# Layer norm, linear attention and routed low-rank gated feed-forward layer

A Trainium2 kernel in Tile, and a series of changes to it. Each change is traced through the code, then its result is given.

The kernel normalizes 16 token tiles, projects keys, accumulates key products per batch in PSUM and routes tokens to experts, then computes queries and the gated feed-forward units with seven block products where a plain scheme takes eight. Gated features and attended queries go to DRAM tiles. They are read back, and a last loop of four `emit_unit` calls combines seven products per unit into `out`. The tensor engine multiplies into PSUM banks, the vector and scalar engines evacuate them, the vector and GPSIMD engines combine the results, and DMAs move data. `manual_schedule` keeps the code's order on the four compute engines, and the framework derives waits and slot releases from the accesses to each tile.

## The inputs

The reference program's inputs, by name, type and shape:

~~~text
L0_attn_x: float32 [2, 1024, 512]
L0_attn_wq: float32 [512, 512]
L0_attn_bq: float32 [512]
L0_attn_wk: float32 [512, 512]
L0_attn_bk: float32 [512]
L0_attn_wv: float32 [512, 512]
L0_attn_bv: float32 [512]
L0_attn_wo: float32 [512, 512]
L0_attn_bo: float32 [512]
L0_ffn_W_router: float32 [512, 8]
L0_ffn_W_gate: float32 [512, 1376]
L0_ffn_W_up: float32 [512, 1376]
L0_ffn_W_down: float32 [1376, 512]
L0_ffn_sA_gate: float32 [512, 8]
L0_ffn_sB_gate: float32 [8, 1376]
L0_ffn_sA_up: float32 [512, 8]
L0_ffn_sB_up: float32 [8, 1376]
L0_ffn_sA_down: float32 [1376, 8]
L0_ffn_sB_down: float32 [8, 512]
L0_ffn_A_gate: float32 [8, 512, 8]
L0_ffn_B_gate: float32 [8, 8, 1376]
L0_ffn_A_up: float32 [8, 512, 8]
L0_ffn_B_up: float32 [8, 8, 1376]
L0_ffn_A_down: float32 [8, 1376, 8]
L0_ffn_B_down: float32 [8, 8, 512]
L0_ffn_expert_bias: float32 [8]
~~~

## The kernel

This version passes the check below.

~~~python
from contextlib import ExitStack
import concourse.bass as bass
import concourse.tile as tile
from concourse import mybir
from concourse.bass import ts
from concourse.masks import make_identity
from concourse._compat import with_exitstack
F32 = mybir.dt.float32
AF = mybir.ActivationFunctionType
ALU = mybir.AluOpType
AX = mybir.AxisListType
P = 128
N_HEADS = 16
TOP_K = 2
LN_EPS = 1e-5
DIV_EPS = 1e-8
@with_exitstack
def layer_kernel(
    ctx: ExitStack,
    tc: tile.TileContext,
    x: bass.AP,
    wqT: bass.AP,
    wkT: bass.AP,
    wvT: bass.AP,
    woT: bass.AP,
    bq: bass.AP,
    bk: bass.AP,
    bv: bass.AP,
    w_router: bass.AP,
    ebias: bass.AP,
    w_gate: bass.AP,
    w_up: bass.AP,
    w_down: bass.AP,
    a_gate: bass.AP,
    b_gate: bass.AP,
    a_up: bass.AP,
    b_up: bass.AP,
    a_down: bass.AP,
    b_down: bass.AP,
    out: bass.AP,
):
    nc = tc.nc
    PSUM = bass.MemoryType.PSUM
    DRAM = bass.MemoryType.DRAM
    EN = mybir.EngineType
    ctx.enter_context(tc.manual_schedule(engines={EN.PE, EN.DVE, EN.Activation, EN.Pool}))
    NT, D = x.shape
    DFF = w_gate.shape[1]
    E = w_router.shape[1]
    LR = a_gate.shape[1]
    RANK = LR // (E + 1)
    ER = E * RANK
    SCALE = 1.0 / RANK
    DK = D // N_HEADS
    HPC = P // DK
    NC = D // P
    NTILE = NT // P
    TB = 512
    TPB = TB // P
    NBATCH = 2
    TPBATCH = NTILE // NBATCH
    BT = NT // NBATCH
    FULL = DFF // P
    NP = FULL // 2
    REST = DFF - FULL * P
    RC = slice(FULL * P, DFF)
    SG = P // 32
    HD = D // 2
    UT = TB // 2
    NQ = UT // P
    NPQ = NC // 2
    def by_chunk(w):
        return w.rearrange("(c p) n -> p c n", p=P)
    def pool(stack, name, bufs=1, **k):
        return stack.enter_context(tc.tile_pool(name=name, bufs=bufs, reuse_waits="tile", **k))
    const = pool(ctx, "const")
    dram = ctx.enter_context(tc.tile_pool(name="dram", bufs=1, space=DRAM))
    slots = pool(ctx, "slots")
    def slot(k, shape, name):
        return slots.tile([P, *shape], F32, tag=f"s{k}", name=name)
    h_dram = [[dram.tile([2, P, 4, UT], F32, name=f"h_dram{b}_{j}") for j in range(NP)] for b in range(NBATCH)]
    r_dram = [dram.tile([2, REST, 2, UT], F32, name=f"r_dram{b}") for b in range(NBATCH)]
    q_dram = [[dram.tile([2, P, 4, UT], F32, name=f"q_dram{b}_{j}") for j in range(NPQ)] for b in range(NBATCH)]
    kvo_dram = [dram.tile([P, NC, D], F32, name=f"kvo_dram{b}") for b in range(NBATCH)]
    ffn_stack = ExitStack()
    ffn = pool(ffn_stack, "ffn")
    xnT = [[slot(2 * b + i, [2, BT], f"xnT{b}_{i}") for i in range(2)] for b in range(NBATCH)]
    def xt(b, c, cols):
        return xnT[b][c // 2][:, c % 2, cols]
    p2_stack = ExitStack()
    p2 = pool(p2_stack, "p2")
    p2w = pool(p2_stack, "p2w", bufs=2)
    p1_stack = ExitStack()
    p1 = pool(p1_stack, "p1", side="right")
    p1w = pool(p1_stack, "p1w", bufs=2, side="right")
    ident = const.tile([P, P], F32, name="ident")
    make_identity(nc, ident)
    x_sb = {}
    x_ring = slot(9, [4, D], "x_ring")
    def load_x(i):
        x_sb[i] = x_ring[:, i % 4, :]
        nc.sync.dma_start(out=x_sb[i], in_=x[ts(i, P), :])
    wk_sb = p1.tile([P, NC, D + E], F32, name="wk_sb")
    load_x(0)
    load_x(1)
    nc.scalar.dma_start(out=wk_sb[:, :, D:], in_=by_chunk(w_router))
    bk_sb = p1.tile([P, D], F32, name="bk_sb")
    nc.scalar.dma_start(out=bk_sb, in_=bk.partition_broadcast(P))
    for c in range(NC):
        nc.sync.dma_start(out=wk_sb[:, c, 0:D], in_=wkT[ts(c, P), :])
    load_x(2)
    load_x(3)
    a_in = p1.tile([P, NC, 2, LR], F32, name="a_in")
    for i, a in enumerate((a_gate, a_up)):
        nc.sync.dma_start(out=a_in[:, :, i, :], in_=by_chunk(a))
    ad_sb = const.tile([P, FULL + 1, LR], F32, name="ad_sb")
    nc.sync.dma_start(out=ad_sb[:, 0:FULL, :], in_=by_chunk(a_down[0 : FULL * P, :]))
    nc.sync.dma_start(out=ad_sb[0:REST, FULL, :], in_=a_down[RC, :])
    eb_sb = p2.tile([P, E], F32, name="eb_sb")
    nc.sync.dma_start(out=eb_sb, in_=ebias.partition_broadcast(P))
    bv_sb = p1.tile([P, NC], F32, name="bv_sb")
    with nc.allow_non_contiguous_dma("one column for each chunk"):
        nc.sync.dma_start(out=bv_sb, in_=bv.rearrange("(c p) -> p c", p=P))
    bq_sb = p2.tile([P, NC], F32, name="bq_sb")
    nc.sync.dma_start(out=bq_sb, in_=bq)
    n_sa = 2 * NC + FULL + 1
    n_sat = (n_sa + SG - 1) // SG
    sat = const.tile([P, n_sat, P], F32, name="sat")
    sa = p2.tile([P, n_sat * SG, 32], F32, name="sa")
    ones = p1.tile([P, P], F32, name="ones")
    nc.gpsimd.memset(ones, 1.0)
    ksd = []
    for b in range(NBATCH):
        t = p2.tile([P, 2, NC, 32], F32, name=f"ksd{b}")
        nc.gpsimd.memset(t, 0.0)
        ksd.append(t)
    nc.gpsimd.memset(sa, 0.0)
    agu_sb = p2.tile([P, NC, 2 * ER], F32, name="agu_sb")
    def gather_factors():
        for i in range(2):
            nc.gpsimd.tensor_copy(sa[:, i * NC : (i + 1) * NC, 0:RANK], a_in[:, :, i, ER:LR])
            nc.gpsimd.tensor_copy(agu_sb[:, :, i * ER : (i + 1) * ER], a_in[:, :, i, 0:ER])
        nc.gpsimd.tensor_copy(sa[:, 2 * NC : 2 * NC + FULL, 0:RANK], ad_sb[:, 0:FULL, ER:LR])
        nc.gpsimd.tensor_copy(sa[0:REST, 2 * NC + FULL, 0:RANK], ad_sb[0:REST, FULL, ER:LR])
    before = p2.tile([P, E, E], F32, name="before")
    nc.gpsimd.memset(before, 0.0)
    for e in range(1, E):
        nc.gpsimd.memset(before[:, e, 0:e], 1.0)
    spread = p2.tile([P, 2, P], F32, name="spread")
    def make_spread():
        for c in range(SG):
            rows = slice(c * 32, (c + 1) * 32)
            for g in range(2):
                nc.gpsimd.tensor_copy(
                    spread[rows, g, :].rearrange("p (h k) -> p h k", k=DK),
                    ident[rows, :]
                    .rearrange("p (c h j) -> p c h j", h=HPC, j=32 // HPC)[:, c, :, 4 * g : 4 * g + 1]
                    .to_broadcast([32, HPC, DK]),
                )
    mv = p1.tile([P, NTILE, nc.vector.BN_AGGR_DIM], F32, name="mv")
    rstd = p1.tile([P, NTILE], F32, name="rstd")
    wT = [const.tile([P, BT], F32, name=f"wT{b}") for b in range(NBATCH)]
    psum1 = ExitStack()
    ps_kv_pool = pool(psum1, "ps_kv", space=PSUM)
    ps_pool = [pool(psum1, "ps1", bufs=4, space=PSUM)]
    def bank(name, shape=None):
        return ps_pool[0].tile(shape or [P, TB], F32, tag="ps", name=name)
    def moments(first, n):
        for i in range(first, first + n):
            st = p1w.tile([P, nc.vector.BN_STATS_DIM], F32, tag="st", name=f"st{i}")
            nc.vector.bn_stats(out=st, in_=x_sb[i])
            nc.vector.bn_aggr(out=mv[:, i, :], in_=st)
    def deviations(first, n):
        sl = slice(first, first + n)
        ve = p1w.tile([P, TPB], F32, tag="ve", name=f"ve{first}")[:, 0:n]
        nc.vector.tensor_scalar_add(ve, mv[:, sl, 1], LN_EPS)
        sd = p1w.tile([P, TPB], F32, tag="sd", name=f"sd{first}")[:, 0:n]
        nc.scalar.activation(sd, ve, AF.Sqrt)
        r0 = p1w.tile([P, TPB], F32, tag="r0", name=f"r0{first}")[:, 0:n]
        nc.vector.reciprocal(r0, sd)
        nt = p1w.tile([P, TPB], F32, tag="nt", name=f"nt{first}")[:, 0:n]
        nc.vector.tensor_mul(nt, r0, r0)
        nc.vector.tensor_mul(nt, nt, ve)
        nc.vector.tensor_scalar(nt, nt, -0.5, 1.5, ALU.mult, ALU.add)
        nc.vector.tensor_mul(rstd[:, sl], r0, nt)
    xns = {}
    def norm(i):
        xns[i] = p1w.tile([P, D], F32, tag="xn", name=f"xn{i}", bufs=4)
        nc.vector.tensor_scalar(
            xns[i], x_sb[i], mv[:, i, 0:1], rstd[:, i : i + 1], ALU.subtract, ALU.mult
        )
    def transpose_x(i):
        pt = bank(f"pt{i}", [P, NC, P])
        for c in range(NC):
            nc.tensor.transpose(pt[:, c, :], xns[i][:, ts(c, P)], ident)
        for k in range(2):
            nc.scalar.copy(xnT[i // TPBATCH][k][:, :, ts(i % TPBATCH, P)], pt[:, 2 * k : 2 * k + 2, :])
    lg = {}
    def project_k(i):
        cols = ts(i % TPBATCH, P)
        pk = [bank(f"pk{i}_{s}", [P, HD + s * E]) for s in range(2)]
        for c in range(NC):
            for s in range(2):
                nc.tensor.matmul(
                    pk[s], xt(i // TPBATCH, c, cols), wk_sb[:, c, s * HD : (s + 1) * HD + s * E],
                    start=(c == 0), stop=(c == NC - 1),
                )
        g, t = i // TPB, i % TPB
        if t == 0:
            lg[g] = p2.tile([P, TPB, E], F32, tag="lg", name=f"lg{g}", bufs=2)
        nc.scalar.copy(lg[g][:, t, :], pk[1][:, HD:])
        kt = p1w.tile([P, D], F32, tag="kt", name=f"kt{i}")
        for s in range(2):
            nc.vector.tensor_add(kt[:, ts(s, HD)], pk[s][:, 0:HD], bk_sb[:, ts(s, HD)])
        ek = p1w.tile([P, D], F32, tag="ek", name=f"ek{i}")
        nc.vector.tensor_scalar_min(ek, kt, 0.0)
        nc.scalar.activation(ek, ek, AF.Exp)
        return kt, ek
    def elu_k(kt, ek):
        nc.vector.scalar_tensor_tensor(kt, kt, 0.0, ek, ALU.max, ALU.add)
    def accumulate(i, pg, ksum, xn, kt):
        j = i % TPBATCH
        if j == 0:
            nc.gpsimd.tensor_copy(ksum, kt)
        else:
            nc.gpsimd.tensor_add(ksum, ksum, kt)
        for m in range(NC):
            nc.tensor.matmul(pg[m], xn[:, ts(m, P)], kt, start=(j == 0), stop=(j == TPBATCH - 1))
    class Finish:
        def __init__(self, b, pg, ksum):
            self.b, self.pg, self.ksum = b, pg, ksum
        def copies(self):
            self.gt = slot(7, [NC, D], f"gt{self.b}")
            for m in range(NC):
                nc.scalar.copy(self.gt[:, m, :], self.pg[m])
        def sums(self):
            pr = bank(f"pr{self.b}")
            nc.tensor.matmul(pr, ones, self.ksum, start=True, stop=True)
            self.ksr = p1.tile([P, D], F32, tag="ksr", name=f"ksr{self.b}")
            nc.scalar.copy(self.ksr, pr)
            pc = bank(f"pc{self.b}", [P, NC])
            for c in range(NC):
                nc.tensor.matmul(pc[:, c : c + 1], self.ksum[:, ts(c, P)], ones[:, 0:1], start=True, stop=True)
            for h in range(HPC):
                rows = slice(h * DK, (h + 1) * DK)
                for g in range(2):
                    nc.vector.tensor_copy(
                        ksd[self.b][rows, g, :, 8 * h + 4 * g : 8 * h + 4 * g + 4],
                        pc[rows, :].unsqueeze(2).to_broadcast([DK, NC, 4]),
                    )
        def values(self):
            self.kvd = p1.tile([P, NC, P], F32, tag="kvd", name=f"kvd{self.b}")
            nc.gpsimd.memset(self.kvd, 0.0)
            pv = bank(f"pv{self.b}", [P, NC, P])
            for c in range(NC):
                for m in range(NC):
                    nc.tensor.matmul(
                        pv[:, c, :], wv_sb[:, m, ts(c, P)], self.gt[:, m, ts(c, P)], start=(m == 0), stop=(m == NC - 1)
                    )
            for c in range(NC):
                for h in range(HPC):
                    rows = slice(h * DK, (h + 1) * DK)
                    at = slice(c * P + h * DK, c * P + (h + 1) * DK)
                    nc.vector.scalar_tensor_tensor(
                        self.kvd[rows, c, rows], self.ksr[rows, at], bv_sb[rows, c : c + 1], pv[rows, c, rows],
                        ALU.mult, ALU.add,
                    )
        def outputs(self):
            for c in range(NC):
                po = bank(f"pko{self.b}_{c}")
                nc.tensor.matmul(po, self.kvd[:, c, :], wo_sb[:, c, :], start=True, stop=True)
                nc.scalar.copy(self.gt[:, c, :], po)
            nc.sync.dma_start(out=kvo_dram[self.b], in_=self.gt)
    def shared_factors(i):
        pa = bank(f"psa{i}")
        nc.tensor.matmul(
            pa[:, 0:P], sa[:, i * SG : (i + 1) * SG, :].rearrange("p s r -> p (s r)"), ident, start=True, stop=True
        )
        nc.scalar.mul(sat[:, i, :], pa[:, 0:P], SCALE)
    def route(n):
        sc = p2.tile([P, TPB, E], F32, tag="sc", name=f"sc{n}")
        nc.scalar.activation(sc, lg[n], AF.Sigmoid)
        bi = p2.tile([P, TPB, E], F32, tag="bi", name=f"bi{n}")
        nc.vector.tensor_add(bi, sc, eb_sb.unsqueeze(1).to_broadcast([P, TPB, E]))
        sh = [P, TPB, E, E]
        bj = bi.unsqueeze(2).to_broadcast(sh)
        be = bi.unsqueeze(3).to_broadcast(sh)
        gt = p2.tile(sh, F32, tag="gt", name=f"gt{n}")
        nc.vector.tensor_tensor(gt, bj, be, ALU.is_gt)
        eq = p2.tile(sh, F32, tag="eq", name=f"eq{n}")
        nc.vector.tensor_tensor(eq, bj, be, ALU.is_equal)
        nc.vector.tensor_mul(eq, eq, before.unsqueeze(1).to_broadcast(sh))
        nc.vector.tensor_add(gt, gt, eq)
        rank = p2.tile([P, TPB, E], F32, tag="rank", name=f"rank{n}")
        nc.vector.tensor_reduce(rank, gt, AX.X, ALU.add)
        ws = p2.tile([P, TPB, E], F32, tag="ws", name=f"ws{n}")
        nc.vector.scalar_tensor_tensor(ws, rank, TOP_K - 0.5, sc, ALU.is_lt, ALU.mult)
        sm = p2.tile([P, TPB], F32, tag="sm", name=f"sm{n}")
        nc.vector.tensor_reduce(sm, ws, AX.X, ALU.add)
        nc.vector.tensor_scalar_add(sm, sm, DIV_EPS)
        nc.vector.reciprocal(sm, sm)
        nc.vector.tensor_scalar_mul(sm, sm, SCALE)
        nc.vector.tensor_mul(ws, ws, sm.unsqueeze(2).to_broadcast([P, TPB, E]))
        wx = p2.tile([P, TPB, 2, ER], F32, tag="wx", name=f"wx{n}")
        for t in range(TPB):
            nc.gpsimd.tensor_copy(
                wx[:, t, :, :].rearrange("p i (e r) -> p i e r", r=RANK),
                ws[:, t, :].unsqueeze(1).unsqueeze(3).to_broadcast([P, 2, E, RANK]),
            )
        return wx
    def weights_across(n, wx):
        pw = bank(f"pw{n}")
        for t in range(TPB):
            nc.tensor.transpose(pw[:, ts(t, P)], wx[:, t, :, :].rearrange("p i r -> p (i r)"), ident)
        nc.scalar.copy(wT[n // 2][:, ts(n % 2, TB)], pw)
    tsum = []
    def token_sums(b):
        b11, b12 = xnT[b][0][:, :, 0:TB], xnT[b][0][:, :, TB:BT]
        b21, b22 = xnT[b][1][:, :, 0:TB], xnT[b][1][:, :, TB:BT]
        ts_ = {1: b11, 2: b21, 3: b22}
        tsum.append(ts_)
        t12 = slot(10 if b == 0 else 9, [2, 2, TB], f"t12_{b}")
        ts_[5], ts_[6] = t12[:, 0], t12[:, 1]
        nc.gpsimd.tensor_sub(ts_[5], b12, b11)
        yield
        nc.gpsimd.tensor_sub(ts_[6], b22, ts_[5])
        yield
        t34 = slot(11, [2, 2, TB], "t34_0") if b == 0 else tsp.tile([P, 2, 2, TB], F32, tag="t2", name="t34_1")
        ts_[7], ts_[4] = t34[:, 0], t34[:, 1]
        nc.gpsimd.tensor_sub(ts_[7], b22, b12)
        yield
        nc.gpsimd.tensor_sub(ts_[4], b21, ts_[6])
        yield
    wqs = []
    def query_weight_sums():
        t = slot(8, [4, 2, HD], "wq_sums")
        a = wq_sb.rearrange("p (k2 k) (m2 m) -> p k2 k m2 m", k=2, m=HD)
        a11, a12, a21, a22 = (a[:, k2, :, m2, :] for m2 in range(2) for k2 in range(2))
        wqs.extend((None, a11, a12, t[:, 3], a22, t[:, 0], t[:, 1], t[:, 2]))
        nc.gpsimd.tensor_add(t[:, 0], a21, a22)
        yield
        nc.gpsimd.tensor_sub(t[:, 1], t[:, 0], a11)
        yield
        nc.gpsimd.tensor_sub(t[:, 2], a11, a21)
        yield
        nc.gpsimd.tensor_sub(t[:, 3], a12, t[:, 1])
        yield
    for i in range(2):
        moments(i, 1)
        deviations(i, 1)
        norm(i)
        load_x(i + 4)
    transpose_x(0)
    moments(2, 2)
    deviations(2, 2)
    wq_sums, sums0, sums1 = query_weight_sums(), token_sums(0), token_sums(1)
    late = None
    fin = []
    wx = {}
    for i in range(NTILE):
        if i == 0:
            wv_sb = slot(4, [NC, D], "wv_sb")
            nc.sync.dma_start(out=wv_sb, in_=by_chunk(wvT))
        if i == 1:
            wo_sb = slot(5, [NC, D], "wo_sb")
            nc.sync.dma_start(out=wo_sb, in_=by_chunk(woT))
        if i == 2:
            wq_sb = slot(6, [NC, D], "wq_sb")
            nc.sync.dma_start(out=wq_sb, in_=by_chunk(wqT))
        if 0 < i < NTILE - 1:
            transpose_x(i + 1)
        if i + 2 < NTILE:
            norm(i + 2)
        if i + 6 < NTILE:
            load_x(i + 6)
        kt, ek = project_k(i)
        if i == 0:
            transpose_x(1)
        more = i % 2 == 1 and i + 3 < NTILE
        if more:
            moments(i + 3, 2)
        elu_k(kt, ek)
        if more:
            deviations(i + 3, 2)
        n = i // TPB - 1
        if i % TPB == 0 and n >= 0:
            wx[n] = route(n)
        if i % TPB == 2 and n >= 0:
            weights_across(n, wx[n])
        if i % TPBATCH == 3 and fin:
            fin[0].outputs()
        if i == 1:
            gather_factors()
            make_spread()
        if 3 <= i < 3 + n_sat:
            shared_factors(i - 3)
        if late is not None:
            accumulate(*late)
            if i % TPBATCH == 0:
                fin.append(Finish(i // TPBATCH - 1, late[1], late[2]))
                fin[0].copies()
            if i % TPBATCH == 1 and fin:
                fin[0].sums()
                fin[0].values()
        if i % TPBATCH == 0:
            pg = [ps_kv_pool.tile([P, D], F32, tag=f"pg{m}", name=f"pg{i}_{m}") for m in range(NC)]
            ksum = p1.tile([P, D], F32, tag="ksum", name=f"ksum{i}")
        late = (i, pg, ksum, xns.pop(i), kt)
        if 3 <= i < 7:
            next(wq_sums)
        if TPBATCH + 2 <= i < TPBATCH + 6:
            next(sums0)
    bgu_sb = ffn.tile([2 * ER, DFF], F32, name="bgu_sb")
    for i, w in enumerate((b_gate, b_up)):
        nc.sync.dma_start(out=bgu_sb[i * ER : (i + 1) * ER, :], in_=w[0:ER, :])
    xa = [ffn.tile([P, BT], F32, name=f"xa{b}") for b in range(NBATCH)]
    bdiff = ffn.tile([2 * ER, NP * P], F32, name="bdiff")
    qt = {}
    def query_unit(b, c, hooks):
        if b == 0:
            q = {(k, g): p2w.tile([P, TB], F32, tag=f"qt{k}{g}", name=f"qt{k}{g}", bufs=1)
                 for k in (c, c + NPQ) for g in range(2)}
        else:
            t = slot(4 + c, [4, TB], f"qt1_{c}")
            q = {(k, g): t[:, 2 * i + g, :] for i, k in enumerate((c, c + NPQ)) for g in range(2)}
        qt.update({(b, k, g): v for (k, g), v in q.items()})
        c11, c12, c21, c22 = (q[k, g] for k in (c, c + NPQ) for g in range(2))
        def product(p):
            pq = bank(f"pq{p}_{b}_{c}")
            for k in range(2):
                nc.tensor.matmul(
                    pq, wqs[p][:, k, ts(c, P)], tsum[b][p][:, k, :], start=(k == 0), stop=(k == 1)
                )
            return pq
        def elu(k, g):
            v = q[k, g]
            eq = p2w.tile([P, TB], F32, tag="tmp", name=f"eq{b}_{k}_{g}", bufs=3)
            nc.vector.tensor_scalar(eq, v, bq_sb[:, k : k + 1], 0.0, ALU.add, ALU.min)
            nc.scalar.activation(v, v, AF.Relu, bias=bq_sb[:, k : k + 1])
            nc.scalar.activation(eq, eq, AF.Exp)
            eng = nc.vector if c == NPQ - 1 and (k, g) in ((c, 1), (c + NPQ, 0)) else nc.gpsimd
            later(lambda: eng.tensor_add(v, v, eq))
        def hook(name):
            for f in hooks.get(name, ()):
                f()
        nc.scalar.copy(c21, product(1))
        nc.vector.tensor_add(c11, c21, product(2))
        elu(c, 0)
        hook("P2")
        nc.vector.tensor_add(c21, c21, product(6))
        flush()
        hook("P6")
        nc.vector.tensor_add(c12, c21, product(5))
        hook("P5")
        p7 = product(7)
        nc.vector.tensor_add(c22, c12, p7)
        nc.vector.tensor_add(c21, c21, p7)
        elu(c + NPQ, 1)
        hook("P7")
        nc.vector.tensor_add(c12, c12, product(3))
        flush()
        elu(c, 1)
        hook("P3")
        nc.vector.tensor_add(c21, c21, product(4))
        flush()
        elu(c + NPQ, 0)
        hook("P4")
        flush()
    pending = []
    def later(f):
        pending.append(f)
    def flush():
        while pending:
            pending.pop(0)()
    def low_rank_in(n):
        b, g = divmod(n, 2)
        cols = ts(g, TB)
        pa = bank(f"pxa{n}")
        for c in range(NC):
            nc.tensor.matmul(pa, agu_sb[:, c, :], xt(b, c, cols), start=(c == 0), stop=(c == NC - 1))
        nc.vector.tensor_mul(xa[b][:, cols], pa, wT[b][:, cols])
    dens = {}
    def denominators(b):
        pd = bank(f"pd{b}")
        for g in range(2):
            for c in range(NC):
                nc.tensor.matmul(
                    pd[c * 32 : (c + 1) * 32, :], ksd[b][:, g, c, :], qt[b, c, g], start=(g == 0), stop=(g == 1)
                )
        den = p2w.tile([P, TB], F32, tag="den", name=f"den{b}", bufs=1)
        nc.vector.tensor_scalar_add(den, pd, DIV_EPS)
        nc.vector.reciprocal(den, den)
        dens[b] = den
    def attend(b, g):
        pb = []
        for c in range(NC):
            rows = slice(c * 32, (c + 1) * 32)
            pb.append(bank(f"pb{b}_{g}_{c}"))
            nc.tensor.matmul(pb[c], spread[rows, g, :], dens[b][rows, :], start=True, stop=True)
        for c in range(NC):
            v = qt[b, c, g]
            nc.vector.tensor_mul(v, v, pb[c])
            j, i = c % NPQ, c // NPQ
            nc.sync.dma_start(
                out=q_dram[b][j][:, :, 2 * i + g, :].rearrange("s p n -> p s n"),
                in_=v.rearrange("p (s n) -> p s n", n=UT),
            )
    A11, A12, A21, A22, S1, S2, S3, S4 = range(8)
    A_OF = {1: A11, 2: A12, 3: S4, 4: A22, 5: S1, 6: S2, 7: S3}
    wsum = {}
    def load_weights(j):
        ws = []
        for i, w in enumerate((w_gate, w_up)):
            if j % 2 and i == 0:
                t = slot(8, [8, 2 * P], f"w{i}_{j}")
            elif j % 2:
                t = tsp.tile([P, 8, 2 * P], F32, tag="t3", name=f"w{i}_{j}")
            else:
                t = tsp.tile([P, 8, 2 * P], F32, tag=f"t{i}", name=f"w{i}_{j}")
            v = t.rearrange("p s (k m) -> p s k m", m=P)
            for half in range(2):
                f = (j + half * NP) * P
                nc.sync.dma_start(
                    out=v[:, 2 * half : 2 * half + 2, :, :].rearrange("p s k m -> p (s k) m"),
                    in_=by_chunk(w)[:, :, f : f + P],
                )
            ws.append(t)
        sb = ffn.tile([P, 2, 2, P], F32, tag="sb", name=f"sb{j}", bufs=2)
        for i, w in enumerate((b_gate, b_up)):
            for k in range(SG):
                nc.sync.dma_start(
                    out=sb[k * 32 : k * 32 + RANK, i, :, :],
                    in_=w[ER:LR, 0 : 2 * NP * P].rearrange("r (h n) -> r h n", h=2)[:, :, ts(j, P)],
                )
        wsum[j] = (ws, sb)
    def fold_pe(j, i):
        sb = wsum[j][1]
        pf = []
        for k in range(NC):
            rows = slice(k * 32, k * 32 + RANK)
            pf.append(bank(f"pf{i}_{j}_{k}"))
            nc.tensor.matmul(pf[k][:, 0 : 2 * P], sat[rows, i, :], sb[rows, i, :, :], start=True, stop=True)
        return pf
    def fold_dve(j, i, pf):
        t = wsum[j][0][i]
        v = t.rearrange("p s (k m) -> p s k m", m=P)
        for k in range(NC):
            at = v[:, k // 2 : k // 2 + 3 : 2, k % 2, :]
            nc.vector.tensor_add(at, at, pf[k][:, 0 : 2 * P].rearrange("p (h m) -> p h m", h=2))
        nc.vector.tensor_add(t[:, S1, :], t[:, A21, :], t[:, A22, :])
        nc.vector.tensor_sub(t[:, S3, :], t[:, A11, :], t[:, A21, :])
        nc.vector.tensor_sub(t[:, S2, :], t[:, S1, :], t[:, A11, :])
        nc.vector.tensor_sub(t[:, S4, :], t[:, A12, :], t[:, S2, :])
    wx[3] = route(3)
    def last_sums():
        accumulate(*late)
        fin.append(Finish(1, late[1], late[2]))
        fin[1].copies()
    def eight_banks():
        psum1.close()
        ps_pool[0] = pool(ctx, "ps", bufs=8, space=PSUM)
    query_unit(0, 0, {
        "P2": [last_sums],
        "P5": [eight_banks, lambda: fin[1].sums(), lambda: next(sums1), lambda: next(sums1)],
        "P3": [lambda: weights_across(3, wx[3])],
    })
    query_unit(0, 1, {
        "P2": [lambda: fin[1].values()],
        "P7": [lambda: fin[1].outputs()],
    })
    p1_stack.close()
    tsp = pool(ctx, "tsp", side="right")
    load_weights(0)
    for _ in range(2):
        next(sums1)
    nc.gpsimd.tensor_sub(bdiff, bgu_sb[:, 0 : NP * P], bgu_sb[:, NP * P : 2 * NP * P])
    low_rank_in(0)
    denominators(0)
    low_rank_in(1)
    def fold(j, i):
        return lambda: fold_dve(j, i, fold_pe(j, i))
    query_unit(1, 0, {
        "P2": [lambda: attend(0, 0)],
        "P7": [lambda: attend(0, 1)],
    })
    query_unit(1, 1, {
        "P6": [fold(0, 0)],
        "P7": [fold(0, 1)],
    })
    load_weights(1)
    low_rank_in(2)
    denominators(1)
    low_rank_in(3)
    def u_tile(name):
        return up_.tile([P, TB], F32, tag="u", name=name)
    def gated(gate, up, m, tag, store):
        h = hp.tile([P, TB], F32, tag="h", name=f"h{tag}")
        nc.scalar.activation(h[0:m, :], gate[0:m, :], AF.Sigmoid)
        def rest():
            nc.vector.tensor_mul(h[0:m, :], h[0:m, :], gate[0:m, :])
            nc.vector.tensor_mul(h[0:m, :], h[0:m, :], up[0:m, :])
            store(h)
        later(rest)
    def unit(j, b, hooks):
        ws = wsum[j][0]
        tag = f"{j}_{b}"
        f1, f2 = ts(j, P), ts(j + NP, P)
        blk = [ts(0, TB), ts(1, TB)]
        ps = {}
        c = {}
        def low_rank(terms):
            for p, w, cols, g in terms:
                for m in range(2):
                    ps[m, p] = bank(f"p{p}{m}_{tag}")
                    rows = slice(m * ER, (m + 1) * ER)
                    nc.tensor.matmul(ps[m, p], w[rows, cols], xa[b][rows, blk[g]], start=True, stop=False)
        def products(p):
            for m in range(2):
                first = (m, p) not in ps
                if first:
                    ps[m, p] = bank(f"p{p}{m}_{tag}")
                for k in range(2):
                    nc.tensor.matmul(
                        ps[m, p], ws[m][:, A_OF[p], ts(k, P)], tsum[b][p][:, k, :],
                        start=first and k == 0, stop=(k == 1),
                    )
            return ps[0, p], ps[1, p]
        def gate(half, g):
            def store(h):
                nc.sync.dma_start(
                    out=h_dram[b][j][:, :, 2 * half + g, :].rearrange("s p n -> p s n"),
                    in_=h.rearrange("p (s n) -> p s n", n=UT),
                )
            gated(c[0, half, g], c[1, half, g], P, f"{half}{g}_{tag}", store)
        def hook(name):
            for f in hooks.get(name, ()):
                f()
        low_rank([(2, bgu_sb, f1, 0), (5, bgu_sb, f2, 1)])
        u = [u_tile(f"u{m}_{tag}") for m in range(2)]
        u4 = [u_tile(f"v{m}_{tag}") for m in range(2)]
        pp = products(1)
        for m in range(2):
            nc.scalar.copy(u[m], pp[m])
        hook("P1")
        pp = products(2)
        for m in range(2):
            c[m, 0, 0] = u_tile(f"c11{m}_{tag}")
            nc.vector.tensor_add(c[m, 0, 0], u[m], pp[m])
        flush()
        gate(0, 0)
        pp = products(6)
        for m in range(2):
            nc.vector.tensor_add(u[m], u[m], pp[m])
        hook("P6")
        pp = products(5)
        for m in range(2):
            nc.vector.tensor_add(u4[m], u[m], pp[m])
        flush()
        hook("P5")
        pp = products(7)
        for m in range(2):
            c[m, 1, 1] = u_tile(f"c22{m}_{tag}")
            nc.vector.tensor_add(c[m, 1, 1], u4[m], pp[m])
            nc.vector.tensor_add(u[m], u[m], pp[m])
        gate(1, 1)
        hook("P7")
        low_rank([(3, bdiff, f1, 1), (4, bgu_sb, f2, 0)])
        pp = products(3)
        for m in range(2):
            nc.vector.tensor_add(u4[m], u4[m], pp[m])
            c[m, 0, 1] = u4[m]
        flush()
        gate(0, 1)
        pp = products(4)
        for m in range(2):
            nc.vector.tensor_add(u[m], u[m], pp[m])
            c[m, 1, 0] = u[m]
        flush()
        gate(1, 0)
    def rest_weights():
        t = p3.tile([P, 2, NC, REST], F32, name="w_rest")
        sb = p3.tile([P, 2, REST], F32, name="sb_rest")
        for i, (w, bw) in enumerate(((w_gate, b_gate), (w_up, b_up))):
            nc.sync.dma_start(out=t[:, i, :, :], in_=by_chunk(w)[:, :, RC])
            for k in range(SG):
                nc.sync.dma_start(out=sb[k * 32 : k * 32 + RANK, i, :], in_=bw[ER:LR, RC])
        return t, sb
    def fold_rest(i):
        t, sb = w_rest
        pf = []
        for k in range(NC):
            rows = slice(k * 32, k * 32 + RANK)
            pf.append(bank(f"pfr{i}_{k}"))
            nc.tensor.matmul(pf[k][:, 0:REST], sat[rows, i, :], sb[rows, i, :], start=True, stop=True)
        for k in range(NC):
            nc.vector.tensor_add(t[:, i, k, :], t[:, i, k, :], pf[k][:, 0:REST])
    def rest(b):
        ws = w_rest[0]
        ps = {}
        for g in range(2):
            for m in range(2):
                ps[m, g] = bank(f"pr{m}_{b}_{g}")
                rows = slice(m * ER, (m + 1) * ER)
                nc.tensor.matmul(ps[m, g][0:REST, :], bgu_sb[rows, RC], xa[b][rows, ts(g, TB)], start=True, stop=False)
        for g in range(2):
            for m in range(2):
                for k in range(NC):
                    nc.tensor.matmul(
                        ps[m, g][0:REST, :], ws[:, m, k, :], xt(b, k, ts(g, TB)), start=False, stop=(k == NC - 1)
                    )
            flush()
            def store(h, g=g):
                nc.sync.dma_start(
                    out=r_dram[b][:, :, g, :].rearrange("s p n -> p s n"),
                    in_=h[0:REST, :].rearrange("p (s n) -> p s n", n=UT),
                )
            gated(ps[0, g], ps[1, g], REST, f"r{b}_{g}", store)
    B_OF = {1: 0, 2: 2, 3: 3, 4: 7, 5: 4, 6: 5, 7: 6}
    def block_diffs(t):
        nc.gpsimd.tensor_sub(t[:, 4, :], t[:, 1, :], t[:, 0, :])
        nc.gpsimd.tensor_sub(t[:, 5, :], t[:, 3, :], t[:, 4, :])
        nc.gpsimd.tensor_sub(t[:, 6, :], t[:, 3, :], t[:, 1, :])
        nc.gpsimd.tensor_sub(t[:, 7, :], t[:, 2, :], t[:, 5, :])
    wd = []
    def load_down(j, k):
        t = slot(k, [8, 2 * P], f"wd{j}")
        for half in range(2):
            nc.sync.dma_start(
                out=t[:, 2 * half : 2 * half + 2, :].rearrange("p s n -> p (s n)"),
                in_=w_down[ts(j + half * NP, P), :],
            )
        wd.append(t)
    def fold_down(j, half):
        f = j + half * NP
        v = wd[j][:, 2 * half : 2 * half + 2, :].rearrange("p s n -> p (s n)")
        i = 2 * NC + f
        rows = slice(i % SG * 32, i % SG * 32 + RANK)
        pf = bank(f"pfd{f}")
        nc.tensor.matmul(pf, sat[rows, i // SG, :], sb_d[rows, :], start=True, stop=True)
        nc.vector.tensor_add(v, v, pf)
        if half == 1:
            block_diffs(wd[j])
    def load_kvo(b):
        ws = []
        for j in range(NPQ):
            if j == 0:
                t = tsp.tile([P, 8, 2 * P], F32, tag="t3", name=f"kvo{b}_0")
            else:
                t = slot(0, [8, 2 * P], f"kvo{b}_1")
            for half in range(2):
                nc.sync.dma_start(
                    out=t[:, 2 * half : 2 * half + 2, :].rearrange("p s n -> p (s n)"),
                    in_=kvo_dram[b][:, j + half * NPQ, :],
                )
            ws.append(t)
        return ws
    def load_last():
        sb = tsp.tile([P, D], F32, name="sb_d")
        for k in range(SG):
            nc.sync.dma_start(out=sb[k * 32 : k * 32 + RANK, :], in_=b_down[ER:LR, :])
        wdr = tsp.tile([REST + 1, D], F32, name="wdr")
        nc.sync.dma_start(out=wdr[0:REST, :], in_=w_down[RC, :])
        nc.sync.dma_start(out=wdr[REST : REST + 1, :], in_=b_down[LR : LR + 1, :])
        bd = tsp.tile([2 * ER, D], F32, name="bd_sb")
        for i in range(2):
            nc.sync.dma_start(out=bd[i * ER : (i + 1) * ER, :], in_=b_down[0:ER, :])
        diffs = [tsp.tile([w.shape[0], HD], F32, name=n) for w, n in ((wdr, "wdr_diff"), (bd, "bd_diff"))]
        return sb, wdr, bd, *diffs
    def fold_down_rest():
        i = 2 * NC + FULL
        rows = slice(i % SG * 32, i % SG * 32 + RANK)
        pf = bank("pfdr")
        nc.tensor.matmul(pf[0:REST, :], sat[rows, i // SG, 0:REST], sb_d[rows, :], start=True, stop=True)
        nc.vector.tensor_add(wdr[0:REST, :], wdr[0:REST, :], pf[0:REST, :])
        for t, w in ((wdr_diff, wdr), (bd_diff, bd_sb)):
            nc.gpsimd.tensor_sub(t, w[:, 0:HD], w[:, HD:D])
    sb_d, wdr, bd_sb, wdr_diff, bd_diff = load_last()
    attend(1, 0)
    attend(1, 1)
    p2_stack.close()
    ph3 = ExitStack()
    up_ = pool(ph3, "u", bufs=11)
    hp = pool(ph3, "hp", bufs=4)
    p3 = pool(ph3, "p3")
    RING = ("s1", "s10", "s11", "t0", "t1", "s2", "s3", "s9", "t2")
    NF = NP + NPQ
    feats = {}
    def load_feature(u, i):
        at = RING[(NF * u + i) % len(RING)]
        t = (slots if at[0] == "s" else tsp).tile([P, 8, UT], F32, tag=at, name=f"f{u}_{i}")
        b, s = divmod(u, 2)
        nc.sync.dma_start(out=t[:, 0:4, :], in_=h_dram[b][i][s] if i < NP else q_dram[b][i - NP][s])
        feats[u, i] = t
    def feature_sums(u, i):
        t = feats[u, i]
        nc.vector.tensor_add(t[:, 4, :], t[:, 1, :], t[:, 3, :])
        nc.vector.tensor_sub(t[:, 6, :], t[:, 0, :], t[:, 1, :])
        nc.vector.tensor_sub(t[:, 5, :], t[:, 4, :], t[:, 0, :])
        nc.vector.tensor_sub(t[:, 7, :], t[:, 2, :], t[:, 5, :])
    for j in range(NP):
        if 0 < j < NP - 1:
            load_weights(j + 1)
        if j < NP - 1:
            load_down(j, 4 + j)
        else:
            load_down(j, 8)
        if j == 2:
            w_rest = rest_weights()
        for b in range(NBATCH):
            hooks = {"P5": [lambda j=j, b=b: fold_down(j, b)]}
            if j + 1 < NP:
                hooks["P5"].append(fold(j + 1, b))
            elif b == 0:
                hooks["P6"] = [lambda: fold_rest(0)]
                hooks["P5"].append(lambda: fold_rest(1))
            else:
                hooks["P6"] = [fold_down_rest]
            unit(j, b, hooks)
            if j == NP - 1:
                if b == 1:
                    for i in range(3):
                        feature_sums(0, i)
                    for i in range(3, 5):
                        load_feature(0, i)
                rest(b)
                if b == 0:
                    kvo = load_kvo(0)
                    for t in kvo:
                        block_diffs(t)
                    for i in range(3):
                        load_feature(0, i)
    flush()
    for i in range(3, 5):
        feature_sums(0, i)
    ph3.close()
    ffn_stack.close()
    for i in range(5, NF):
        load_feature(0, i)
        feature_sums(0, i)
    p4w = pool(ctx, "p4w", bufs=2)
    H_OF = {1: 0, 2: 2, 3: 7, 4: 3, 5: 4, 6: 5, 7: 6}
    ORDER = (1, 6, 5, 2, 7, 3, 4)
    d1, d2 = slice(0, HD), slice(HD, D)
    def load_unit(u):
        b, s = divmod(u, 2)
        hr = p4w.tile([REST + 1, 2, UT], F32, tag="hr", name=f"hr{u}")
        nc.gpsimd.memset(hr[REST : REST + 1, :, :], 1.0)
        nc.sync.dma_start(out=hr[0:REST, 0:2, :], in_=r_dram[b][s])
        xr = []
        for g in range(2):
            t = p4w.tile([P, NQ, D], F32, tag=f"xr{g}", name=f"xr{u}_{g}")
            first = b * BT + g * TB + s * UT
            nc.sync.dma_start(out=t, in_=x[first : first + UT, :].rearrange("(q p) d -> p q d", p=P))
            xr.append((t, first))
        return hr, xr
    def emit_unit(u, loaded, last):
        hr, xr = loaded
        b, s = divmod(u, 2)
        ps = {p: bank(f"po{p}_{u}", [P, NQ, HD]) for p in ORDER}
        def term(p, q, lhsT, rhs, start=False, stop=False):
            nc.tensor.matmul(ps[p][:, q, :], lhsT, rhs, start=start, stop=stop, skip_group_check=True)
        def products(n, w):
            f = feats[u, n]
            for p in ORDER:
                for q in range(NQ):
                    term(p, q, f[:, H_OF[p], ts(q, P)], w[:, B_OF[p], :],
                         start=(n == 0 and q == 0), stop=(n == NF - 1 and p in (1, 6, 5)))
        for n in range(NP):
            products(n, wd[n])
            if n == 1 and not last:
                for i in range(2):
                    load_feature(u + 1, i)
                    feature_sums(u + 1, i)
        ph = bank(f"ph{u}", [P, UT])
        chunks = [(feats[u, j][:, 2 * half : 2 * half + 2, :], ad_sb[:, j + half * NP, 0:ER])
                  for j in range(NP) for half in range(2)]
        chunks.append((hr[0:REST], ad_sb[0:REST, FULL, 0:ER]))
        for n, (f, a) in enumerate(chunks):
            for g in range(2):
                nc.tensor.matmul(
                    ph[g * ER : (g + 1) * ER, :], a, f[:, g, :],
                    start=(n == 0), stop=(n == len(chunks) - 1), skip_group_check=True,
                )
        had = p4w.tile([P, UT], F32, tag="had", name=f"had{u}")
        for g in range(2):
            rows = slice(g * ER, (g + 1) * ER)
            nc.vector.tensor_mul(had[rows, :], ph[rows, :], wT[b][rows, g * TB + s * UT : g * TB + (s + 1) * UT])
        if not last:
            for i in range(2, NF):
                load_feature(u + 1, i)
        for i in range(NPQ):
            products(NP + i, kvo[i])
        if u == 1:
            kvo_next = load_kvo(1)
            for t in kvo_next:
                block_diffs(t)
            kvo[:] = kvo_next
        def tmp(name):
            return p4w.tile([P, NQ, HD], F32, tag=name, name=f"{name}_{u}")
        (x1, first1), (x2, first2) = xr
        a, u2, u4 = tmp("a"), tmp("u2"), tmp("u4")
        nc.scalar.copy(a, ps[1])
        nc.gpsimd.tensor_add(x1[:, :, d1], x1[:, :, d1], a)
        nc.vector.tensor_add(u2, a, ps[6])
        nc.gpsimd.tensor_add(x2[:, :, d1], x2[:, :, d1], u2)
        nc.vector.tensor_add(u4, u2, ps[5])
        nc.vector.tensor_add(x1[:, :, d2], x1[:, :, d2], u4)
        nc.vector.tensor_add(x2[:, :, d2], x2[:, :, d2], u4)
        left = {2: (0, wdr[:, d1], bd_sb[:, d1]), 7: (1, wdr[:, d2], bd_sb[:, d2]),
                3: (0, wdr[:, d2], bd_sb[:, d2]), 4: (1, wdr_diff, bd_diff)}
        for p, (g, w, _) in left.items():
            for q in range(NQ):
                term(p, q, hr[:, g, ts(q, P)], w)
        for pp in ((2, 7), (3, 4)):
            for q in range(NQ):
                for p in pp:
                    g, _, w = left[p]
                    rows = slice(g * ER, (g + 1) * ER)
                    term(p, q, had[rows, ts(q, P)], w[rows, :], stop=True)
        for t, d, p in ((x1, d1, 2), (x2, d2, 7), (x2, d1, 7), (x1, d2, 3), (x2, d1, 4)):
            nc.vector.tensor_add(t[:, :, d], t[:, :, d], ps[p])
            if p == 7 and d is d1:
                continue
            first = first1 if t is x1 else first2
            nc.sync.dma_start(
                out=out[first : first + UT, d].rearrange("(q p) d -> p q d", p=P), in_=t[:, :, d]
            )
        if not last:
            for i in range(2, NF):
                feature_sums(u + 1, i)
    nxt = load_unit(0)
    for u in range(4):
        this = nxt
        if u < 3:
            nxt = load_unit(u + 1)
        emit_unit(u, this, last=(u == 3))
def _laid_out(inputs):
    import numpy as np
    a = {k: np.asarray(v) for k, v in inputs.items()}
    at = {k[len("L0_attn_"):]: v for k, v in a.items() if k.startswith("L0_attn_")}
    ff = {k[len("L0_ffn_"):]: v for k, v in a.items() if k.startswith("L0_ffn_")}
    d = at["x"].shape[-1]
    def side_by_side(A, sA):
        return np.concatenate([A.transpose(1, 0, 2).reshape(A.shape[1], -1), sA], axis=1)
    def stacked(B, *more):
        return np.concatenate([B.reshape(-1, B.shape[2]), *more], axis=0)
    return {
        "x": at["x"].reshape(-1, d),
        "wqT": at["wq"].T,
        "wkT": at["wk"].T,
        "wvT": at["wv"].T,
        "woT": at["wo"].T,
        "bq": at["bq"].reshape(-1, P).T,
        "bk": at["bk"],
        "bv": at["bv"],
        "w_router": ff["W_router"],
        "ebias": ff["expert_bias"],
        "w_gate": ff["W_gate"],
        "w_up": ff["W_up"],
        "w_down": ff["W_down"],
        "a_gate": side_by_side(ff["A_gate"], ff["sA_gate"]),
        "b_gate": stacked(ff["B_gate"], ff["sB_gate"]),
        "a_up": side_by_side(ff["A_up"], ff["sA_up"]),
        "b_up": stacked(ff["B_up"], ff["sB_up"]),
        "a_down": side_by_side(ff["A_down"], ff["sA_down"]),
        "b_down": stacked(ff["B_down"], ff["sB_down"], at["bo"].reshape(1, -1)),
    }
def kernel(**inputs):
    import numpy as np
    import concourse.bacc as bacc
    from concourse.bass_utils import run_bass_kernel_spmd
    shape = np.asarray(inputs["L0_attn_x"]).shape
    nc = bacc.Bacc("TRN2", target_bir_lowering=False, num_devices=1)
    arrays, args = {}, []
    for name, a in _laid_out(inputs).items():
        a = np.ascontiguousarray(a)
        arrays[f"in_{name}_dram"] = a
        args.append(nc.dram_tensor(f"in_{name}_dram", a.shape, mybir.dt.from_np(a.dtype), kind="ExternalInput").ap())
    args.append(nc.dram_tensor("out_0_dram", (shape[0] * shape[1], shape[2]), F32, kind="ExternalOutput").ap())
    with tile.TileContext(nc) as tc:
        layer_kernel(tc, *args)
    r = run_bass_kernel_spmd(nc, [arrays], core_ids=[0])
    return r.results[0]["out_0_dram"].reshape(shape)
~~~

## The check

Each version is built for the chip and then run in the instruction-level simulator with its race detector on. The run must end, and the outputs must be finite and agree with the reference within bounds. A version can fail by a data race (a PSUM bank conflict among them), a semaphore race, a deadlock, NaN or inf, wrong values, a read of memory that it has not written, or a refusal by the build. The simulator fills memory that was never written with NaN and refuses most reads of bytes that still belong to an earlier tile. Tile gives a tile its slot at its first write; tiles of one tag take their slots in the order in which the code first writes them, while other ready work may be reordered; a deadlock over slots is found when the kernel is built.

## Change 1, to the kernel above

This one passes the check and is taken as given; a later change starts from it.

~~~diff
--- before.py
+++ after.py
@@ -864,7 +864,7 @@
             for p in ORDER:
                 for q in range(NQ):
                     term(p, q, f[:, H_OF[p], ts(q, P)], w[:, B_OF[p], :],
-                         start=(n == 0 and q == 0), stop=(n == NF - 1 and p in (1, 6, 5)))
+                         start=(n == 0 and q == 0), stop=(n == NF - 1 and p in (1, 6, 7)))
         for n in range(NP):
             products(n, wd[n])
             if n == 1 and not last:
~~~

## Change 2, on top of change 1

~~~diff
--- before.py
+++ after.py
@@ -385,6 +385,7 @@
         n = i // TPB - 1
         if i % TPB == 0 and n >= 0:
             wx[n] = route(n)
+        elu_k(kt, ek)
         if i % TPB == 2 and n >= 0:
             weights_across(n, wx[n])
         if i % TPBATCH == 3 and fin:
@@ -394,6 +395,8 @@
             make_spread()
         if 3 <= i < 3 + n_sat:
             shared_factors(i - 3)
+        if i == 4:
+            query_weight_sums()
         if late is not None:
             accumulate(*late)
             if i % TPBATCH == 0:
@@ -764,17 +767,14 @@
         bd = tsp.tile([2 * ER, D], F32, name="bd_sb")
         for i in range(2):
             nc.sync.dma_start(out=bd[i * ER : (i + 1) * ER, :], in_=b_down[0:ER, :])
-        diffs = [tsp.tile([w.shape[0], HD], F32, name=n) for w, n in ((wdr, "wdr_diff"), (bd, "bd_diff"))]
-        return sb, wdr, bd, *diffs
+        return sb, wdr, bd
     def fold_down_rest():
         i = 2 * NC + FULL
         rows = slice(i % SG * 32, i % SG * 32 + RANK)
         pf = bank("pfdr")
         nc.tensor.matmul(pf[0:REST, :], sat[rows, i // SG, 0:REST], sb_d[rows, :], start=True, stop=True)
         nc.vector.tensor_add(wdr[0:REST, :], wdr[0:REST, :], pf[0:REST, :])
-        for t, w in ((wdr_diff, wdr), (bd_diff, bd_sb)):
-            nc.gpsimd.tensor_sub(t, w[:, 0:HD], w[:, HD:D])
-    sb_d, wdr, bd_sb, wdr_diff, bd_diff = load_last()
+    sb_d, wdr, bd_sb = load_last()
     attend(1, 0)
     attend(1, 1)
     p2_stack.close()
@@ -839,13 +839,14 @@
         feature_sums(0, i)
     p4w = pool(ctx, "p4w", bufs=2)
     H_OF = {1: 0, 2: 2, 3: 7, 4: 3, 5: 4, 6: 5, 7: 6}
-    ORDER = (1, 6, 5, 2, 7, 3, 4)
+    ORDER = (1, 6, 7, 2, 5, 3, 4)
     d1, d2 = slice(0, HD), slice(HD, D)
     def load_unit(u):
         b, s = divmod(u, 2)
-        hr = p4w.tile([REST + 1, 2, UT], F32, tag="hr", name=f"hr{u}")
+        hr = p4w.tile([REST + 1, 3, UT], F32, tag="hr", name=f"hr{u}")
         nc.gpsimd.memset(hr[REST : REST + 1, :, :], 1.0)
         nc.sync.dma_start(out=hr[0:REST, 0:2, :], in_=r_dram[b][s])
+        nc.gpsimd.tensor_sub(hr[:, 2, :], hr[:, 0, :], hr[:, 1, :])
         xr = []
         for g in range(2):
             t = p4w.tile([P, NQ, D], F32, tag=f"xr{g}", name=f"xr{u}_{g}")
@@ -871,20 +872,24 @@
                 for i in range(2):
                     load_feature(u + 1, i)
                     feature_sums(u + 1, i)
-        ph = bank(f"ph{u}", [P, UT])
+        ph = bank(f"ph{u}", [P, 2, P])
         chunks = [(feats[u, j][:, 2 * half : 2 * half + 2, :], ad_sb[:, j + half * NP, 0:ER])
                   for j in range(NP) for half in range(2)]
-        chunks.append((hr[0:REST], ad_sb[0:REST, FULL, 0:ER]))
+        chunks.append((hr[0:REST, 0:2, :], ad_sb[0:REST, FULL, 0:ER]))
         for n, (f, a) in enumerate(chunks):
-            for g in range(2):
+            for q in range(NQ):
                 nc.tensor.matmul(
-                    ph[g * ER : (g + 1) * ER, :], a, f[:, g, :],
+                    ph[q * ER : (q + 1) * ER, :, :], a, f[:, :, ts(q, P)],
                     start=(n == 0), stop=(n == len(chunks) - 1), skip_group_check=True,
                 )
-        had = p4w.tile([P, UT], F32, tag="had", name=f"had{u}")
-        for g in range(2):
-            rows = slice(g * ER, (g + 1) * ER)
-            nc.vector.tensor_mul(had[rows, :], ph[rows, :], wT[b][rows, g * TB + s * UT : g * TB + (s + 1) * UT])
+        had = p4w.tile([P, 3, P], F32, tag="had", name=f"had{u}")
+        for q in range(NQ):
+            rows = slice(q * ER, (q + 1) * ER)
+            nc.vector.tensor_mul(
+                had[rows, 0:2, :], ph[rows, :, :],
+                wT[b].rearrange("p (g n) -> p g n", g=2)[rows, :, s * UT + q * P : s * UT + (q + 1) * P],
+            )
+        nc.vector.tensor_sub(had[:, 2, :], had[:, 0, :], had[:, 1, :])
         if not last:
             for i in range(2, NF):
                 load_feature(u + 1, i)
@@ -898,28 +903,26 @@
         def tmp(name):
             return p4w.tile([P, NQ, HD], F32, tag=name, name=f"{name}_{u}")
         (x1, first1), (x2, first2) = xr
-        a, u2, u4 = tmp("a"), tmp("u2"), tmp("u4")
+        a, u2, u3 = tmp("a"), tmp("u2"), tmp("u3")
         nc.scalar.copy(a, ps[1])
         nc.gpsimd.tensor_add(x1[:, :, d1], x1[:, :, d1], a)
         nc.vector.tensor_add(u2, a, ps[6])
-        nc.gpsimd.tensor_add(x2[:, :, d1], x2[:, :, d1], u2)
-        nc.vector.tensor_add(u4, u2, ps[5])
-        nc.vector.tensor_add(x1[:, :, d2], x1[:, :, d2], u4)
-        nc.vector.tensor_add(x2[:, :, d2], x2[:, :, d2], u4)
-        left = {2: (0, wdr[:, d1], bd_sb[:, d1]), 7: (1, wdr[:, d2], bd_sb[:, d2]),
-                3: (0, wdr[:, d2], bd_sb[:, d2]), 4: (1, wdr_diff, bd_diff)}
-        for p, (g, w, _) in left.items():
+        nc.gpsimd.tensor_add(x1[:, :, d2], x1[:, :, d2], u2)
+        nc.vector.tensor_add(u3, u2, ps[7])
+        nc.vector.tensor_add(x2[:, :, d2], x2[:, :, d2], u3)
+        nc.vector.tensor_add(x2[:, :, d1], x2[:, :, d1], u3)
+        of = {5: (1, d2), 2: (0, d1), 3: (2, d2), 4: (1, d1)}
+        for p, (i, d) in of.items():
             for q in range(NQ):
-                term(p, q, hr[:, g, ts(q, P)], w)
-        for pp in ((2, 7), (3, 4)):
-            for q in range(NQ):
-                for p in pp:
-                    g, _, w = left[p]
-                    rows = slice(g * ER, (g + 1) * ER)
-                    term(p, q, had[rows, ts(q, P)], w[rows, :], stop=True)
-        for t, d, p in ((x1, d1, 2), (x2, d2, 7), (x2, d1, 7), (x1, d2, 3), (x2, d1, 4)):
+                term(p, q, hr[:, i, ts(q, P)], wdr[:, d])
+        for p0, p1 in ((5, 2), (2, 5), (3, 4), (4, 3)):
+            for p, q in ((p0, 0), (p1, 1)):
+                i, d = of[p]
+                rows = slice(q * ER, (q + 1) * ER)
+                term(p, q, had[rows, i, :], bd_sb[rows, d], stop=True)
+        for t, d, p in ((x2, d2, 5), (x1, d2, 5), (x1, d1, 2), (x1, d2, 3), (x2, d1, 4)):
             nc.vector.tensor_add(t[:, :, d], t[:, :, d], ps[p])
-            if p == 7 and d is d1:
+            if t is x1 and p == 5:
                 continue
             first = first1 if t is x1 else first2
             nc.sync.dma_start(
~~~

The change reworks the output recombination around `u3` and third planes of `hr` and `had`, drops `wdr_diff` and `bd_diff`, and adds calls of `elu_k` and `query_weight_sums` to the token loop. Two things are to be checked: whether the terms put into `ps[5]`, `ps[2]`, `ps[3]` and `ps[4]` give every block of `out` its exact sum, and whether `kt` equals `max(k, 0)` plus `ek` when `accumulate` reads it.

`of` gives product 5 plane 1 with `d2` and product 3 plane 2 with `d2`. `x1[:, :, d2]` takes both, so plane 1 plus (plane 0 minus plane 1) leaves plane 0; the other three blocks get their own plane directly. The block arithmetic is right.

The low-rank terms use `rows = slice(q * ER, (q + 1) * ER)`, with ER = 64 because `weights_across` turns 2 × ER columns into 128 partitions. The order is (5, q 0) from row 0, (2, q 1) from row 64, (2, q 0) from row 0. The last two are adjacent matmuls of 256 columns into the bank of `ps[2]`, with no wait between them. The Trainium skill, page "PSUM — Partial Sum Buffer", states that different row tiles cannot write one bank at once and that software must synchronize them. This is a race in unit 0.

`elu_k(kt, ek)` already runs before the added call, so `accumulate` reads `max(k, 0)` plus twice `ek`. That second fault shows only when outputs are compared, after the race. `query_weight_sums()` merely creates a generator.

Verdict: it fails with a data race.

Result: the version failed with a data race.

~~~text
PsumBankConflict: PSUM bank conflict (core 0): PE WRITE(po2_0_2965) and the earlier PE WRITE(po2_0_2965) both use PSUM bank 2, partitions 0-31, and nothing orders them: the earlier instruction is PE instruction #1020 and engine PE is only synchronized with PE instructions through #982. PSUM collision: two Tensor Engine matmuls from different row tiles (stationary operands at SBUF partitions 64 and 0, tiling mode 64x128) write the same PSUM bank quadrant (partitions 0-127 and 0-127) without ordering. The PE array runs different row tiles of one tiling mode concurrently; on trn2 this is NRT error 1004 (PSUM_COLLISION) at 4 or more fp32 columns per matmul and silently wrong sums at 1-2 columns. Order the two with a semaphore wait, or put them on different banks. (neuron-cc's scheduler fences such pairs, in a pass concourse does not run; Tile serializes the accesses to each PSUM bank.)
[cut]
~~~

## Change 3, to the kernel above

~~~diff
--- before.py
+++ after.py
@@ -839,13 +839,14 @@
         feature_sums(0, i)
     p4w = pool(ctx, "p4w", bufs=2)
     H_OF = {1: 0, 2: 2, 3: 7, 4: 3, 5: 4, 6: 5, 7: 6}
-    ORDER = (1, 6, 5, 2, 7, 3, 4)
+    ORDER = (1, 6, 7, 2, 5, 3, 4)
     d1, d2 = slice(0, HD), slice(HD, D)
     def load_unit(u):
         b, s = divmod(u, 2)
-        hr = p4w.tile([REST + 1, 2, UT], F32, tag="hr", name=f"hr{u}")
+        hr = p4w.tile([REST + 1, 3, UT], F32, tag="hr", name=f"hr{u}")
         nc.gpsimd.memset(hr[REST : REST + 1, :, :], 1.0)
         nc.sync.dma_start(out=hr[0:REST, 0:2, :], in_=r_dram[b][s])
+        nc.gpsimd.tensor_sub(hr[:, 2, :], hr[:, 0, :], hr[:, 1, :])
         xr = []
         for g in range(2):
             t = p4w.tile([P, NQ, D], F32, tag=f"xr{g}", name=f"xr{u}_{g}")
~~~

The change reorders the products in `ORDER`, exchanging 5 and 7, and gives `hr` a third plane that `load_unit` fills with the difference of the first two. Two things are to be checked: whether each bank in `ps` still gets its `start` matmul first and its complete sum before it is read, and whether `hr[:, 0:2, :]` is written on all `REST + 1` partitions before `tensor_sub` reads it.

`ps` is built over `ORDER`, and `products` loops over the same `ORDER`, so the tiles are created and first written in one sequence. At n = 0 each product's first matmul is q = 0 with `start`. Each tile is 2048 bytes, a bank of its own, so this clears no other product's bits. Both loops still give every bank 2 × NF feature matmuls, all before `nc.vector.tensor_add(u4, u2, ps[5])`; `ps[7]` still collects its two `hr` and two `had` terms before its adds. Seven products and `ph` fill `bufs=8`, and the next unit's banks wait only for accesses that stand earlier in the code. Every bank is started first and complete when read.

The `memset` writes partition REST of `hr` on three planes, and the DMA writes partitions 0 to REST − 1 on planes 0 and 1. `tensor_sub` stands after both, and the framework makes it wait for both. All its input is written. Plane 2 is read by no later line, since `chunks` and `left` use planes 0 and 1. The third plane adds 1 KiB to each of the two `hr` buffers, and the 36 KiB of `p4w` fit in the 38 KiB that the closed `u`, `hp` and `xa` free.

Verdict: it passes the check.

Result: the version passed the check.

## Change 4, on top of change 3

~~~diff
--- before.py
+++ after.py
@@ -764,17 +764,14 @@
         bd = tsp.tile([2 * ER, D], F32, name="bd_sb")
         for i in range(2):
             nc.sync.dma_start(out=bd[i * ER : (i + 1) * ER, :], in_=b_down[0:ER, :])
-        diffs = [tsp.tile([w.shape[0], HD], F32, name=n) for w, n in ((wdr, "wdr_diff"), (bd, "bd_diff"))]
-        return sb, wdr, bd, *diffs
+        return sb, wdr, bd
     def fold_down_rest():
         i = 2 * NC + FULL
         rows = slice(i % SG * 32, i % SG * 32 + RANK)
         pf = bank("pfdr")
         nc.tensor.matmul(pf[0:REST, :], sat[rows, i // SG, 0:REST], sb_d[rows, :], start=True, stop=True)
         nc.vector.tensor_add(wdr[0:REST, :], wdr[0:REST, :], pf[0:REST, :])
-        for t, w in ((wdr_diff, wdr), (bd_diff, bd_sb)):
-            nc.gpsimd.tensor_sub(t, w[:, 0:HD], w[:, HD:D])
-    sb_d, wdr, bd_sb, wdr_diff, bd_diff = load_last()
+    sb_d, wdr, bd_sb = load_last()
     attend(1, 0)
     attend(1, 1)
     p2_stack.close()
@@ -865,27 +862,31 @@
             for p in ORDER:
                 for q in range(NQ):
                     term(p, q, f[:, H_OF[p], ts(q, P)], w[:, B_OF[p], :],
-                         start=(n == 0 and q == 0), stop=(n == NF - 1 and p in (1, 6, 5)))
+                         start=(n == 0 and q == 0), stop=(n == NF - 1 and p in (1, 6, 7)))
         for n in range(NP):
             products(n, wd[n])
             if n == 1 and not last:
                 for i in range(2):
                     load_feature(u + 1, i)
                     feature_sums(u + 1, i)
-        ph = bank(f"ph{u}", [P, UT])
+        ph = bank(f"ph{u}", [P, 2, P])
         chunks = [(feats[u, j][:, 2 * half : 2 * half + 2, :], ad_sb[:, j + half * NP, 0:ER])
                   for j in range(NP) for half in range(2)]
-        chunks.append((hr[0:REST], ad_sb[0:REST, FULL, 0:ER]))
+        chunks.append((hr[0:REST, 0:2, :], ad_sb[0:REST, FULL, 0:ER]))
         for n, (f, a) in enumerate(chunks):
-            for g in range(2):
+            for q in range(NQ):
                 nc.tensor.matmul(
-                    ph[g * ER : (g + 1) * ER, :], a, f[:, g, :],
+                    ph[q * ER : (q + 1) * ER, :, :], a, f[:, :, ts(q, P)],
                     start=(n == 0), stop=(n == len(chunks) - 1), skip_group_check=True,
                 )
-        had = p4w.tile([P, UT], F32, tag="had", name=f"had{u}")
-        for g in range(2):
-            rows = slice(g * ER, (g + 1) * ER)
-            nc.vector.tensor_mul(had[rows, :], ph[rows, :], wT[b][rows, g * TB + s * UT : g * TB + (s + 1) * UT])
+        had = p4w.tile([P, 3, P], F32, tag="had", name=f"had{u}")
+        for q in range(NQ):
+            rows = slice(q * ER, (q + 1) * ER)
+            nc.vector.tensor_mul(
+                had[rows, 0:2, :], ph[rows, :, :],
+                wT[b].rearrange("p (g n) -> p g n", g=2)[rows, :, s * UT + q * P : s * UT + (q + 1) * P],
+            )
+        nc.vector.tensor_sub(had[:, 2, :], had[:, 0, :], had[:, 1, :])
         if not last:
             for i in range(2, NF):
                 load_feature(u + 1, i)
@@ -899,28 +900,29 @@
         def tmp(name):
             return p4w.tile([P, NQ, HD], F32, tag=name, name=f"{name}_{u}")
         (x1, first1), (x2, first2) = xr
-        a, u2, u4 = tmp("a"), tmp("u2"), tmp("u4")
+        a, u2, u3 = tmp("a"), tmp("u2"), tmp("u3")
         nc.scalar.copy(a, ps[1])
         nc.gpsimd.tensor_add(x1[:, :, d1], x1[:, :, d1], a)
         nc.vector.tensor_add(u2, a, ps[6])
-        nc.gpsimd.tensor_add(x2[:, :, d1], x2[:, :, d1], u2)
-        nc.vector.tensor_add(u4, u2, ps[5])
-        nc.vector.tensor_add(x1[:, :, d2], x1[:, :, d2], u4)
-        nc.vector.tensor_add(x2[:, :, d2], x2[:, :, d2], u4)
-        left = {2: (0, wdr[:, d1], bd_sb[:, d1]), 7: (1, wdr[:, d2], bd_sb[:, d2]),
-                3: (0, wdr[:, d2], bd_sb[:, d2]), 4: (1, wdr_diff, bd_diff)}
-        for p, (g, w, _) in left.items():
+        nc.gpsimd.tensor_add(x1[:, :, d2], x1[:, :, d2], u2)
+        nc.vector.tensor_add(u3, u2, ps[7])
+        nc.vector.tensor_add(x2[:, :, d2], x2[:, :, d2], u3)
+        nc.vector.tensor_add(x2[:, :, d1], x2[:, :, d1], u3)
+        of = {5: (1, d2), 2: (0, d1), 3: (2, d2), 4: (1, d1)}
+        def low_rank(pairs):
+            for pq in pairs:
+                for q, p in enumerate(pq):
+                    i, d = of[p]
+                    rows = slice(q * ER, (q + 1) * ER)
+                    term(p, q, had[rows, i, :], bd_sb[rows, d])
+        low_rank(((5, 2), (3, 4)))
+        for p, (i, d) in of.items():
             for q in range(NQ):
-                term(p, q, hr[:, g, ts(q, P)], w)
-        for pp in ((2, 7), (3, 4)):
-            for q in range(NQ):
-                for p in pp:
-                    g, _, w = left[p]
-                    rows = slice(g * ER, (g + 1) * ER)
-                    term(p, q, had[rows, ts(q, P)], w[rows, :], stop=True)
-        for t, d, p in ((x1, d1, 2), (x2, d2, 7), (x2, d1, 7), (x1, d2, 3), (x2, d1, 4)):
+                term(p, q, hr[:, i, ts(q, P)], wdr[:, d])
+        low_rank(((2, 5), (4, 3)))
+        for t, d, p in ((x2, d2, 5), (x1, d2, 5), (x1, d1, 2), (x1, d2, 3), (x2, d1, 4)):
             nc.vector.tensor_add(t[:, :, d], t[:, :, d], ps[p])
-            if p == 7 and d is d1:
+            if t is x1 and p == 5:
                 continue
             first = first1 if t is x1 else first2
             nc.sync.dma_start(
~~~

The change rebuilds the output recombination around `u3` and difference planes of `hr` and `had`, removes `wdr_diff` and `bd_diff`, and issues low-rank terms before and after the `hr` terms without `stop`. Two things are to be checked: whether the two `low_rank` calls cover each product and `q` exactly once with the right plane, and whether `ps[2]` to `ps[5]` hold complete sums when the vector adds read them.

`low_rank(((5, 2), (3, 4)))` issues (p, q) = (5, 0), (2, 1), (3, 0), (4, 1); the second call issues (2, 0), (5, 1), (4, 0), (3, 1). That is eight pairs, each once. `x1[:, :, d2]` takes product 5 with plane 1 and product 3 with plane 0 minus plane 1, which leaves plane 0. Coverage and planes are right.

`rows` follows q, and ER is 64, since `weights_across` turns 2 × ER columns into 128 partitions. Term (2, 1) therefore works from rows 64 to 127 and (2, 0) from rows 0 to 63. Both write 256 columns on all 128 partitions of the one bank of `ps[2]`. Between them stand (3, 0), (4, 1) and eight `hr` terms, matmuls of the same queue. The terms need a wait for `had`, but its writers do not depend on (2, 1). The Trainium skill, page "PSUM — Partial Sum Buffer", leaves it to software to synchronize row tiles that share a bank. Nothing here does, and (2, 0), first in the second call, races with (2, 1). The missing `stop` changes nothing.

Verdict: it fails with a data race.

Result: the version failed with a data race.

~~~text
PsumBankConflict: PSUM bank conflict (core 0): PE WRITE(po2_0_2949) and the earlier PE WRITE(po2_0_2949) both use PSUM bank 2, partitions 0-31, and nothing orders them: the earlier instruction is PE instruction #1012 and engine PE is only synchronized with PE instructions through #982. PSUM collision: two Tensor Engine matmuls from different row tiles (stationary operands at SBUF partitions 64 and 0, tiling mode 64x128) write the same PSUM bank quadrant (partitions 0-127 and 0-127) without ordering. The PE array runs different row tiles of one tiling mode concurrently; on trn2 this is NRT error 1004 (PSUM_COLLISION) at 4 or more fp32 columns per matmul and silently wrong sums at 1-2 columns. Order the two with a semaphore wait, or put them on different banks. (neuron-cc's scheduler fences such pairs, in a pass concourse does not run; Tile serializes the accesses to each PSUM bank.)
[cut]
~~~
